# A change to a kernel

A Trainium2 kernel in raw Bass. Each change is traced through the code before it is run; then its result is given, and at the end why.

## The inputs

From the reference program:

~~~python
kernel_name = 'mk_dlrm_tower_d1_rec_r8_8f3510'
~~~

The reference program's inputs, by name, type and shape:

~~~text
dense_ctx: float32 [1024, 16]
ids: int32 [1024, 32]
tbl_0: float32 [1000, 32]
tbl_1: float32 [125000, 32]
tbl_2: float32 [125000, 32]
tbl_3: float32 [12500, 32]
tbl_4: float32 [12500, 32]
tbl_5: float32 [1000, 32]
tbl_6: float32 [1000, 32]
tbl_7: float32 [1250, 32]
tbl_8: float32 [12500, 32]
tbl_9: float32 [12500, 32]
tbl_10: float32 [12500, 32]
tbl_11: float32 [1000, 32]
tbl_12: float32 [12500, 32]
tbl_13: float32 [1000, 32]
tbl_14: float32 [1000, 32]
tbl_15: float32 [12500, 32]
tbl_16: float32 [125000, 32]
tbl_17: float32 [1250, 32]
tbl_18: float32 [125000, 32]
tbl_19: float32 [1250, 32]
tbl_20: float32 [1250, 32]
tbl_21: float32 [12500, 32]
tbl_22: float32 [1000, 32]
tbl_23: float32 [12500, 32]
tbl_24: float32 [1000, 32]
tbl_25: float32 [1250, 32]
tbl_26: float32 [125000, 32]
tbl_27: float32 [1000, 32]
tbl_28: float32 [125000, 32]
tbl_29: float32 [1250, 32]
tbl_30: float32 [1250, 32]
tbl_31: float32 [1250, 32]
W_top1: float32 [272, 512]
b_top1: float32 [512]
W_top2: float32 [512, 256]
b_top2: float32 [256]
W_top3: float32 [256, 1]
L0_rec_filter_0: float32 [1, 1024, 128]
L0_rec_filter_1: float32 [1, 4096, 128]
~~~

## The kernel

This version passes the check below. Lines that stand in the diff are not repeated here, as marked.

~~~python
from contextlib import ExitStack
import numpy as np
import concourse.bass as bass
from concourse import mybir
ALU = mybir.AluOpType
ACT = mybir.ActivationFunctionType
AX = mybir.AxisListType
F32 = mybir.dt.float32
F32R = mybir.dt.float32r
I32 = mybir.dt.int32
P = 128
B, F, D, N = 1024, 32, 32, 128
GROUPS = B // P
CPG = 8
DPC = D // CPG
COLS = DPC * P
CHUNKS = GROUPS * CPG
# ... lines 18 to 32 stand in the diff
    if s < HEAD:
        return s + PER - HEAD
    k, j = divmod(s - HEAD, PER)
    return j + 2 if k == LAST else j
def decode(s):
    j = place(s)
# ... lines 39 to 89 stand in the diff
        zsum = sb("zsum", [P, 2, B])
        wt1_sb = sb("wt1_sb", [P, 2, H1])
        wt1d_sb = sb("wt1d_sb", [DENSE, H1])
        wt2_sb = sb("wt2_sb", [P, H1 // P, H2])
        wt3_sb = sb("wt3_sb", [P, H2 // P])
        bt1_sb = sb("bt1_sb", [P, H1 // P])
# ... lines 96 to 110 stand in the diff
        y_sb = ring[0:1, 6 * 512:8 * 512]
        ids_in, f1_in, f0_in, const_in, tower_in = (
# ... lines 113 to 141 stand in the diff
            sp.dma_start(wt3_sb[:], wt3).then_inc(tower_in, 16)
# ... lines 143 to 148 stand in the diff
        @block.gpsimd
        def _(pool):
            def load_ids(g):
                nc.gpsimd.tensor_copy(ids_now[:], ids_sb[:, g, :] if isinstance(g, int)
                                      else ids_sb[:, bass.ds(g, 1), :].rearrange("p a f -> p (a f)")
                                      ).then_inc(ids_ready, 1)
                pool.wait_ge(ids_ready, g + 1)
            def gather(f):
# ... lines 157 to 188 stand in the diff
                        gather(f)
            pool.wait_ge(ids_in, 16)
# ... lines 191 to 225 stand in the diff
            def store_e4(c):
                act.wait_ge(e4_spread, c + 1)
                nc.scalar.activation(e4[:], misc[:], ACT.Copy).then_inc(e4_ready, 1)
            def round_16(c):
                act.wait_ge(p16_ready, c + 1)
                if not (isinstance(c, int) and c == 0):
                    act.wait_ge(acc0_done, c)
# ... lines 233 to 302 stand in the diff
                    if half:
                        act.wait_ge(y_sum, 1)
                    nc.scalar.activation(h2[:, m], acc1[:, m], ACT.Relu,
                                         bias=bt2_sb[:, m:m + 1]).then_inc(h2_ready, 1)
                act.wait_ge(y_sum, half + 1)
                nc.scalar.activation(y_sb[:, 512 * half:512 * (half + 1)], acc0[0:1, :],
                                     ACT.Copy).then_inc(y_ready, 1)
        @block.vector
        def _(dve):
            def product(s, n):
                layer, c, item = decode(s)
# ... lines 314 to 339 stand in the diff
                    dve.wait_ge(x16_ready, c)
                nc.vector.tensor_tensor(p16[:], misc[:], e4[:], ALU.mult).then_inc(p16_ready, 1)
            def lo_16(c):
                dve.wait_ge(x16_hi, c + 1)
                nc.vector.tensor_tensor(x16[F:2 * F], p16[F:2 * F], x16[F:2 * F].bitcast(F32),
                                        ALU.subtract).then_inc(x16_ready, 1)
            def zslice(layer, g):
# ... lines 347 to 356 stand in the diff
                z = zslice(1, g)
                nc.vector.scalar_tensor_tensor(out=z, in0=acc1[:, parity], scalar=0.0, in1=z,
                                               op0=ALU.max, op1=ALU.add).then_inc(z1_added, 1)
            def iteration(k, base=None):
# ... lines 361 to 382 stand in the diff
            dve.wait_ge(split_hi, 1)
            nc.vector.tensor_tensor(f16[2 * F:3 * F], w0a_raw[2 * F:3 * F, 4, :],
                                    f16[2 * F:3 * F].bitcast(F32), ALU.subtract).then_inc(split_lo, 1)
            nc.vector.memset(f16[3 * F:4 * F].bitcast(F32), 0.0).then_inc(split_lo, 1)
            dve.wait_ge(split_hi, 2)
            nc.vector.tensor_tensor(f0l[:], w0a_raw[:, 0:4, :], f0h[:].bitcast(F32),
                                    ALU.subtract).then_inc(split_lo, 1)
            dve.wait_ge(split_hi, 3)
            nc.vector.tensor_tensor(f1l[:], w1_raw, f1h[:].bitcast(F32),
                                    ALU.subtract).then_inc(split_lo, 1)
            dve.wait_ge(consts_ready, 2)
# ... lines 394 to 410 stand in the diff
                iteration(1, i)
# ... lines 412 to 419 stand in the diff
            for half in range(2):
                for layer in range(2):
                    gs = slice(half * GROUPS // 2, (half + 1) * GROUPS // 2)
                    nc.vector.tensor_reduce(
                        zsum[:, layer, 512 * half:512 * (half + 1)].rearrange("p (g b) -> p g b", b=P),
                        zacc[:, layer, gs, :].rearrange("p g (d b) -> p g b d", b=P),
                        AX.X, ALU.add).then_inc(z_ready, 1)
        @block.tensor
# ... lines 428 to 464 stand in the diff
                pe.matmul(acc0[:], f16[:], x16[:], start=False, stop=True).then_inc(acc0_done, 1)
            def turn(c):
                pe.wait_ge(staged, c + 1)
# ... lines 468 to 474 stand in the diff
                pe.wait_ge(est_ready, c + 1)
                pe.matmul(misc[:], shift[:, 5], est[:, parity], start=True,
                          stop=True).then_inc(e4_spread, 1)
# ... lines 478 to 484 stand in the diff
                    products(s, n)
# ... lines 486 to 515 stand in the diff
                iteration(0, i)
# ... lines 517 to 523 stand in the diff
                for m in range(H1 // P):
# ... lines 525 to 531 stand in the diff
                              stop=True).then_inc(h1_sum, 1)
                for m in range(H2 // P):
                    if half:
                        pe.wait_ge(h2_ready, m + 1)
                    for t in range(H1 // P):
                        if m == 0:
                            pe.wait_ge(h1_ready, 4 * half + t + 1)
                        mm = pe.matmul(acc1[:, m], wt2_sb[:, t, m * P:(m + 1) * P], h1[:, t],
                                       start=(t == 0), stop=(t == H1 // P - 1))
                    mm.then_inc(h2_sum, 1)
                if half:
                    pe.wait_ge(y_ready, 1)
                for t in range(H2 // P):
                    pe.wait_ge(h2_ready, 2 * half + t + 1)
                    mm = pe.matmul(acc0[0:1, :], wt3_sb[:, t:t + 1], h2[:, t],
# ... lines 547 to 562 stand in the diff
    from concourse.bass_utils import run_bass_kernel_spmd
    x = {k: np.asarray(v) for k, v in inputs.items()}
    f0 = x["L0_rec_filter_0"][0].reshape(F, F, N)
    f = np.arange(F)
    w0a = np.zeros((P, 5, N), np.float32)
    w0b = np.zeros((P, 4, N), np.float32)
    for s in range(16):
        r = slice((s % 4) * F, (s % 4 + 1) * F)
        w0a[r, s // 4] = f0[f, (f + s) % F]
        if s:
# ... lines 573 to 579 stand in the diff
        "dense_t": np.ascontiguousarray(x["dense_ctx"].T),
        "wt1": x["W_top1"][:2 * N], "wt1d": x["W_top1"][2 * N:], "wt2": x["W_top2"],
        "wt3": np.ascontiguousarray(x["W_top3"].reshape(H2 // P, P).T),
        "bt1": np.ascontiguousarray(x["b_top1"].reshape(H1 // P, P).T),
        "bt2": np.ascontiguousarray(x["b_top2"].reshape(H2 // P, P).T),
    }
    arrays = {f"in_{k}": np.ascontiguousarray(v) for k, v in arrays.items()}
    nc = bacc.Bacc("TRN2", target_bir_lowering=False, num_devices=1)
    ap = {k: nc.dram_tensor(k, v.shape, mybir.dt.from_np(v.dtype), kind="ExternalInput").ap()
          for k, v in arrays.items()}
    out = nc.dram_tensor("out", (B,), F32, kind="ExternalOutput").ap()
    build(nc, [ap[f"in_tbl_{i}"] for i in range(F)], ap["in_ids"], ap["in_w0a"], ap["in_w0b"],
          ap["in_w1"], ap["in_consts"], ap["in_dense_t"], ap["in_wt1"], ap["in_wt1d"], ap["in_wt2"],
          ap["in_wt3"], ap["in_bt1"], ap["in_bt2"], out)
    r = run_bass_kernel_spmd(nc, [arrays], core_ids=[0])
    return r.results[0]["out"].reshape(B, 1)
~~~

## The check

Each version is built for the chip and then run in the instruction-level simulator with its race detector on. The run must end, and the outputs must be finite and agree with the reference within bounds. A version can fail by a data race, a semaphore race, a deadlock, NaN or inf, wrong values, a read of memory that it has not written, or a refusal by the build. The simulator fills memory that was never written with NaN and refuses most reads of bytes that still belong to an earlier tile.

## Change 1, to the kernel above

~~~diff
--- before.py
+++ after.py
@@ -18,15 +18,18 @@
 LAST = CHUNKS - 1
 TILES0 = 4
 DENSE, H1, H2 = 16, 512, 256
-PAIRS = F // 2
-HALF = PAIRS // 2
+HPT, MPT = 4, 32
+HG, MG = F // HPT, N // MPT
+PAIRS = HG * MG // 2
+EARLY, LATE = 4, 12
 PER = 2 + PAIRS
-HEAD = 2 + HALF
+HEAD = 2 + EARLY
 STEPS = CHUNKS * PER
 AHEAD = 4
 DELTA = 2
-SPREADS, PRODS, HIS, LOS = 2, 4, 6, 4
-DVE_SUBS = (1, 4, 6, 9, 12, 14, 17)
+BANKS, PRODS, HIS, LOS = 4, 6, 4, 4
+POOL, DVE, FULL = range(3)
+KIND = [{"P": POOL, "D": DVE, "F": FULL}[x] for x in "PDPFPFPDFPPFPDFPFP"]
 def place(s):
     if s < 2:
         return s
@@ -39,51 +42,73 @@
     k = -1 if s < HEAD else (s - HEAD) // PER
     if j < 2:
         return 0, k + 1, j
-    if j < 2 + HALF:
-        return 1, k, j - 2 + HALF
-    return 1, k + 1, j - 2 - HALF
-def on_dve(s):
-    return place(s) in DVE_SUBS
-DVE_PER = len(DVE_SUBS)
-POOL_PER = PER - DVE_PER
-DVE_BEFORE = [0]
+    if j < 2 + LATE:
+        return 1, k, j - 2 + EARLY
+    return 1, k + 1, j - 2 - LATE
+def kind(s):
+    return KIND[place(s)]
+BEFORE = [[0, 0, 0]]
 for _s in range(STEPS):
-    DVE_BEFORE.append(DVE_BEFORE[-1] + on_dve(_s))
-def dve_before(s):
-    return DVE_BEFORE[s]
-def pool_before(s):
-    return s - DVE_BEFORE[s]
+    BEFORE.append([c + (kind(_s) == x) for x, c in enumerate(BEFORE[-1])])
+RATE = [KIND.count(x) for x in range(3)]
+SPLIT_RATE = RATE[POOL] + RATE[DVE]
+def before(s, x):
+    return BEFORE[s][x]
+def split_before(s):
+    return BEFORE[s][POOL] + BEFORE[s][DVE]
+def split_step(i):
+    s = i
+    while split_before(s + 1) <= i:
+        s += 1
+    return s
+BANK, FREED = [], []
+_last, _n = {}, 0
+for _s in range(STEPS):
+    _layer, _, _item = decode(_s)
+    _w = 2 if _layer == 0 else 1
+    if _layer == 1 and _item % 2:
+        BANK.append(BANK[-1])
+        FREED.append(None)
+    else:
+        BANK.append(_n % BANKS)
+        FREED.append(max((_last.get((_n + x) % BANKS, -1) for x in range(_w))))
+        _n += _w
+    for _x in range(_w):
+        _last[BANK[-1] + _x] = _s
 def last_step(chunk):
-    return HEAD + PER * chunk + (1 if chunk < LAST else -1) + HALF
+    return HEAD + PER * chunk + (1 if chunk < LAST else -1) + LATE
+FULL_ITEMS = [(j - 2 + EARLY if j < 2 + LATE else j - 2 - LATE) for j in range(2, PER) if KIND[j] == FULL]
 def build(nc, tables, ids, w0a, w0b, w1, consts, dense_t, wt1, wt1d, wt2, wt3, bt1, bt2, out):
     with ExitStack() as ctx:
         def sb(name, shape, dt=F32):
             return ctx.enter_context(nc.sbuf_tensor(name, shape, dt))
         def sem(name):
             return ctx.enter_context(nc.semaphore(name))
-        spread = ctx.enter_context(nc.psum_tensor("spread", [P, SPREADS, 2, COLS], F32))
+        espread = ctx.enter_context(nc.psum_tensor("espread", [P, BANKS, COLS], F32))
         acc1 = ctx.enter_context(nc.psum_tensor("acc1", [P, 2, COLS], F32))
         acc0 = ctx.enter_context(nc.psum_tensor("acc0", [P, COLS], F32))
         misc = ctx.enter_context(nc.psum_tensor("misc", [P, COLS], F32))
         prod = sb("prod", [P, PRODS, 2, COLS])
         hi = sb("hi", [P, HIS, 2, COLS], F32R)
         lo = sb("lo", [P, LOS, 2, COLS], F32R)
-        f1h = sb("f1h", [P, F, N], F32R)
-        f1l = sb("f1l", [P, F, N], F32R)
+        f1h = sb("f1h", [P, HG * MG, N], F32R)
+        f1l = sb("f1l", [P, HG * MG, N], F32R)
+        f1 = sb("f1", [P, len(FULL_ITEMS), 2, N])
         f0h = sb("f0h", [P, TILES0, N], F32R)
         f0l = sb("f0l", [P, TILES0, N], F32R)
         f16 = sb("f16", [P, N], F32R)
-        pick = sb("pick", [P, F, P], F32R)
+        pick = sb("pick", [P, HG, P], F32R)
         shift = sb("shift", [P, 6, P], F32R)
         ident = sb("ident", [P, P])
         ids_sb = sb("ids_sb", [P, GROUPS, F], I32)
         ids_now = sb("ids_now", [P, F], I32)
         rows = sb("rows", [P, F, D])
-        emb = sb("emb", [P, 2 * CPG, DPC, 2 * F], F32R)
-        stage = sb("stage", [P, DPC, 2, 2 * F])
+        emb = sb("emb", [P, 2, F, D])
+        stage = sb("stage", [P, DPC, 4, F], F32R)
         est = sb("est", [P, 2, COLS], F32R)
         e4 = sb("e4", [P, COLS])
-        c0 = sb("c0", [P, 2, COLS])
+        c0 = sb("c0", [P, COLS])
+        cspread = sb("cspread", [P, 2, MG, COLS])
         p16 = sb("p16", [P, COLS])
         x16 = sb("x16", [P, COLS], F32R)
         zacc = sb("zacc", [P, 2, GROUPS, COLS])
@@ -96,15 +121,15 @@
         bt2_sb = sb("bt2_sb", [P, H2 // P])
         dense_sb = sb("dense_sb", [DENSE, B])
         raw = zacc[:].rearrange("p a g c -> p (a g c)")
-        w1_raw = raw[:, 0:F * N].rearrange("p (h n) -> p h n", n=N)
+        w1_raw = raw[:, 0:HG * MG * N].rearrange("p (t n) -> p t n", n=N)
         at = F * N
         w0a_raw = raw[:, at:at + 5 * N].rearrange("p (t n) -> p t n", n=N)
         at += 5 * N
         w0b_raw = raw[:, at:at + 4 * N].rearrange("p (t n) -> p t n", n=N)
         at += 4 * N
-        pick_raw = raw[:, at:at + F]
-        at += F
-        shift_raw = raw[:, at:at + 6 * P].rearrange("p (t n) -> p t n", n=P)
+        const_raw = raw[:, at:at + (HG + 6) * P]
+        pick_raw = const_raw[:, 0:HG * P].rearrange("p (t n) -> p t n", n=P)
+        shift_raw = const_raw[:, HG * P:].rearrange("p (t n) -> p t n", n=P)
         ring = prod[:].rearrange("p a b c -> p (a b c)")
         h1 = ring[:, 0:4 * 512].rearrange("p (m c) -> p m c", c=512)
         h2 = ring[:, 4 * 512:6 * 512].rearrange("p (m c) -> p m c", c=512)
@@ -113,29 +138,38 @@
             sem(x) for x in ("ids_in", "f1_in", "f0_in", "const_in", "tower_in"))
         split_hi, f0_sum, split_lo, consts_ready, cleared = (
             sem(x) for x in ("split_hi", "f0_sum", "split_lo", "consts_ready", "cleared"))
-        ids_ready, gathered, emb_hi, emb_ready = (
-            sem(x) for x in ("ids_ready", "gathered", "emb_hi", "emb_ready"))
-        staged, turned, est_ready, e4_spread, e4_ready = (
-            sem(x) for x in ("staged", "turned", "est_ready", "e4_spread", "e4_ready"))
+        ids_ready, gathered, emb_ready = (sem(x) for x in ("ids_ready", "gathered", "emb_ready"))
+        stage_zero, stage_hi, staged, turned, est_ready, e4_spread, e4_ready = (
+            sem(x) for x in ("stage_zero", "stage_hi", "staged", "turned", "est_ready", "e4_spread", "e4_ready"))
         spread_ready, prod_ready, hi_ready, lo_pool, lo_dve, step_done = (
             sem(x) for x in ("spread_ready", "prod_ready", "hi_ready", "lo_pool", "lo_dve", "step_done"))
         s16_spread, p16_ready, x16_hi, x16_ready, acc0_done, c0_ready = (
             sem(x) for x in ("s16_spread", "p16_ready", "x16_hi", "x16_ready", "acc0_done", "c0_ready"))
+        cspread_in = [sem("cspread_in_even"), sem("cspread_in_odd")]
         z0_added, z1_added, z_ready = (sem(x) for x in ("z0_added", "z1_added", "z_ready"))
         h1_sum, h1_ready, h2_sum, h2_ready, y_sum, y_ready, stored = (
             sem(x) for x in ("h1_sum", "h1_ready", "h2_sum", "h2_ready", "y_sum", "y_ready", "stored"))
+        CSPREAD = 16 * MG * HPT
+        TOWER_IN = 16 * (len(FULL_ITEMS) + 7)
         def two(ap):
             return ap.unsqueeze(1).to_broadcast([P, 2, COLS])
+        def emb_chunk(c):
+            g = c // CPG
+            if isinstance(c, int):
+                return emb[:, g % 2, :, c % CPG * DPC:(c % CPG + 1) * DPC].rearrange("p f d -> p d f")
+            return emb[:, bass.ds(g % 2, 1), :, bass.ds((c % CPG) * DPC, DPC)].rearrange(
+                "p a f d -> p d (a f)")
         block = ctx.enter_context(nc.Block())
         @block.sync
         def _(sp):
             sp.dma_start(ids_sb[:], ids.rearrange("(g p) f -> p g f", p=P)).then_inc(ids_in, 16)
-            sp.dma_start(raw[:, F * N + 9 * N:F * N + 9 * N + F + 6 * P],
-                         consts[:, 0:F + 6 * P]).then_inc(const_in, 16)
-            sp.dma_start(ident[:], consts[:, F + 6 * P:]).then_inc(const_in, 16)
+            sp.dma_start(const_raw, consts[:, 0:(HG + 6) * P]).then_inc(const_in, 16)
+            sp.dma_start(ident[:], consts[:, (HG + 6) * P:]).then_inc(const_in, 16)
             sp.dma_start(w0a_raw, w0a).then_inc(f0_in, 16)
             sp.dma_start(w0b_raw, w0b).then_inc(f0_in, 16)
             sp.dma_start(w1_raw, w1).then_inc(f1_in, 16)
+            for i, item in enumerate(FULL_ITEMS):
+                sp.dma_start(f1[:, i], w1[:, 2 * item:2 * item + 2]).then_inc(tower_in, 16)
             sp.dma_start(wt1_sb[:], wt1.rearrange("(t p) n -> p t n", p=P)).then_inc(tower_in, 16)
             sp.dma_start(wt1d_sb[:], wt1d).then_inc(tower_in, 16)
             sp.dma_start(wt2_sb[:], wt2.rearrange("(t p) n -> p t n", p=P)).then_inc(tower_in, 16)
@@ -143,6 +177,17 @@
             sp.dma_start(bt1_sb[:], bt1).then_inc(tower_in, 16)
             sp.dma_start(bt2_sb[:], bt2).then_inc(tower_in, 16)
             sp.dma_start(dense_sb[:], dense_t).then_inc(tower_in, 16)
+            def spread_c0(c, parity):
+                sp.wait_ge(c0_ready, c + 1)
+                for mg in range(MG):
+                    for r in range(HPT):
+                        sp.dma_start(cspread[MPT * r:MPT * (r + 1), parity, mg, :],
+                                     c0[MPT * mg:MPT * (mg + 1), :]).then_inc(cspread_in[parity], 16)
+            spread_c0(0, 0)
+            spread_c0(1, 1)
+            with sp.Fori(0, (CHUNKS - 2) // 2) as i:
+                for c in (2, 3):
+                    spread_c0(i * 2 + c, c % 2)
             sp.wait_ge(y_ready, 2)
             sp.dma_start(out.unsqueeze(0), y_sb).then_inc(stored, 16)
             sp.wait_ge(stored, 16)
@@ -157,32 +202,25 @@
                 nc.gpsimd.indirect_dma_start(
                     rows[:, f, :], None, tables[f],
                     bass.IndirectOffsetOnAxis(ap=ids_now[:, f:f + 1], axis=0)).then_inc(gathered, 16)
-            def split_rows(g, parity, first=False):
+            def keep_rows(g, parity):
                 pool.wait_ge(gathered, (g + 1) * (16 * F))
-                if not first:
+                if not (isinstance(g, int) and g < 2):
                     pool.wait_ge(staged, (g - 1) * CPG)
-                src = rows[:].rearrange("p f d -> p d f")
-                if isinstance(parity, int):
-                    half = emb[:, CPG * parity:CPG * (parity + 1), :, :]
-                else:
-                    half = emb[:, bass.ds(parity * CPG, CPG), :, :]
-                half = half.rearrange("p c d x -> p (c d) x")
-                nc.gpsimd.tensor_copy(half[:, :, 0:F], src).then_inc(emb_hi, 1)
-                pool.wait_ge(emb_hi, g + 1)
-                nc.gpsimd.tensor_tensor(half[:, :, F:2 * F], src, half[:, :, 0:F].bitcast(F32),
-                                        ALU.subtract).then_inc(emb_ready, 1)
-                pool.wait_ge(emb_ready, g + 1)
+                half = emb[:, parity] if isinstance(parity, int) else \
+                    emb[:, bass.ds(parity, 1)].rearrange("p a f d -> p (a f) d")
+                nc.gpsimd.dma_start(half, rows[:]).then_inc(emb_ready, 16)
             def sub(s, base=None, per=0):
                 def n(rate, const):
                     return const if base is None else base * (rate * per) + const
-                pool.wait_ge(hi_ready, n(PER, s + 1))
-                if s >= LOS:
-                    pool.wait_ge(step_done, n(PER, s + 1 - LOS))
-                nc.gpsimd.tensor_tensor(lo[:, s % LOS], prod[:, s % PRODS],
-                                        hi[:, s % HIS].bitcast(F32), ALU.subtract).then_inc(lo_pool, 1)
+                i = split_before(s)
+                pool.wait_ge(hi_ready, n(SPLIT_RATE, i + 1))
+                if i >= LOS:
+                    pool.wait_ge(step_done, n(PER, split_step(i - LOS) + 1))
+                nc.gpsimd.tensor_tensor(lo[:, i % LOS], prod[:, s % PRODS],
+                                        hi[:, i % HIS].bitcast(F32), ALU.subtract).then_inc(lo_pool, 1)
             def iteration(k, fields, base=None, per=0):
-                js = range(HALF if k == LAST else PER)
-                mine = [s for s in (HEAD + k * PER + j for j in js) if not on_dve(s)]
+                js = range(LATE if k == LAST else PER)
+                mine = [s for s in (HEAD + k * PER + j for j in js) if kind(s) == POOL]
                 for i, s in enumerate(mine):
                     sub(s, base, per)
                     for f in fields[len(fields) * i // len(mine):len(fields) * (i + 1) // len(mine)]:
@@ -191,35 +229,33 @@
             load_ids(0)
             for f in range(F):
                 gather(f)
-            split_rows(0, 0, first=True)
+            keep_rows(0, 0)
+            pool.wait_ge(emb_ready, 16)
             load_ids(1)
             for s in range(HEAD):
-                if not on_dve(s):
+                if kind(s) == POOL:
                     sub(s)
-            for k in range(6):
-                iteration(k, range(6 * k, min(6 * k + 6, F)))
-            split_rows(1, 1, first=True)
+            for k in range(5):
+                iteration(k, range(F * k // 5, F * (k + 1) // 5))
+            keep_rows(1, 1)
+            iteration(5, range(0))
             with pool.Fori(0, GROUPS - 2) as i:
+                pool.wait_ge(emb_ready, i * 16 + 32)
                 load_ids(i + 2)
                 for m in range(CPG):
-                    fields = range(5 * m, min(5 * m + 5, F))
-                    iteration(6 + m, fields, i, CPG)
-                split_rows(i + 2, i % 2)
+                    iteration(6 + m, range(F * m // 7, F * (m + 1) // 7) if m < 7 else range(0), i, CPG)
+                    if m == 6:
+                        keep_rows(i + 2, i % 2)
             for k in range(6 + CPG * (GROUPS - 2), CHUNKS):
                 iteration(k, range(0))
         @block.scalar
         def _(act):
-            def stage_chunk(c, ring_at, group):
-                act.wait_ge(emb_ready, group + 1)
-                if not (isinstance(c, int) and c == 0):
+            def stage_chunk(c):
+                static = isinstance(c, int)
+                act.wait_ge(emb_ready, (c // CPG + 1) * 16)
+                if not (static and c == 0):
                     act.wait_ge(turned, c)
-                src = emb[:].bitcast(F32).rearrange("p a d x -> p (a d x)")
-                size = DPC * 2 * F
-                src = (src[:, bass.ds(ring_at * size, size)] if not isinstance(ring_at, int)
-                       else src[:, ring_at * size:(ring_at + 1) * size])
-                src = src.rearrange("p (d x) -> p d x", d=DPC)
-                nc.scalar.activation(stage[:], src.unsqueeze(2).to_broadcast([P, DPC, 2, 2 * F]),
-                                     ACT.Copy).then_inc(staged, 1)
+                nc.scalar.activation(stage[:, :, 0, :], emb_chunk(c), ACT.Copy).then_inc(stage_hi, 1)
             def store_est(c, parity):
                 act.wait_ge(turned, c + 1)
                 nc.scalar.activation(est[:, parity], misc[:], ACT.Copy).then_inc(est_ready, 1)
@@ -233,70 +269,73 @@
                 nc.scalar.activation(x16[:], p16[:], ACT.Copy).then_inc(x16_hi, 1)
             def relu_c0(c, parity, used=None):
                 act.wait_ge(acc0_done, c + 1)
+                if not (isinstance(c, int) and c == 0):
+                    act.wait_ge(z0_added, c + 1)
+                    act.wait_ge(cspread_in[1 - parity], ((c - 1) // 2 + 1) * (16 * MG * HPT))
                 if used is not None:
                     act.wait_ge(prod_ready, used)
-                nc.scalar.activation(c0[:, parity], acc0[:], ACT.Relu).then_inc(c0_ready, 1)
+                nc.scalar.activation(c0[:], acc0[:], ACT.Relu).then_inc(c0_ready, 1)
             def round_step(s, n):
+                if kind(s) == FULL:
+                    return
+                i = split_before(s)
                 act.wait_ge(prod_ready, n(PER, s + 1))
-                if s >= HIS:
-                    act.wait_ge(step_done, n(PER, s + 1 - HIS))
-                nc.scalar.activation(hi[:, s % HIS], prod[:, s % PRODS], ACT.Copy).then_inc(hi_ready, 1)
+                if i >= HIS:
+                    act.wait_ge(step_done, n(PER, split_step(i - HIS) + 1))
+                nc.scalar.activation(hi[:, i % HIS], prod[:, s % PRODS], ACT.Copy).then_inc(hi_ready, 1)
             def iteration(k, base=None):
                 def n(rate, const):
                     return const if base is None else base * (rate * 2) + const
-                for j in range(HALF if k == LAST else PER):
+                for j in range(LATE if k == LAST else PER):
                     s = HEAD + k * PER + j
                     round_step(s, n)
                     j = place(s)
                     if j == 2 and k < LAST:
                         round_16(n(1, k + 1))
-                    if j == 5 and k + 2 < CHUNKS:
-                        c = n(1, k + 2)
-                        stage_chunk(c, c % (2 * CPG), c // CPG)
+                    if j == 7 and k + 2 < CHUNKS:
+                        stage_chunk(n(1, k + 2))
                     if j == 6 and k < LAST:
                         relu_c0(n(1, k + 1), (k + 1) % 2, n(PER, last_step(k - 1) + 1))
-                    if j == 9 and k + 2 < CHUNKS:
+                    if j == 12 and k + 2 < CHUNKS:
                         store_est(n(1, k + 2), k % 2)
-                    if j == 12 and k + 2 < CHUNKS:
+                    if j == 15 and k + 2 < CHUNKS:
                         store_e4(n(1, k + 2))
             def static(rate, const):
                 return const
             act.wait_ge(const_in, 32)
             nc.scalar.activation(shift[:], shift_raw, ACT.Copy).then_inc(consts_ready, 1)
-            nc.scalar.activation(pick[:], pick_raw.unsqueeze(2).to_broadcast([P, F, P]),
-                                 ACT.Copy).then_inc(consts_ready, 1)
+            nc.scalar.activation(pick[:], pick_raw, ACT.Copy).then_inc(consts_ready, 1)
             act.wait_ge(f0_in, 32)
             nc.scalar.activation(f16[:], w0a_raw[:, 4, :], ACT.Copy).then_inc(split_hi, 1)
             act.wait_ge(f0_sum, 1)
             nc.scalar.activation(f0h[:], w0a_raw[:, 0:4, :], ACT.Copy).then_inc(split_hi, 1)
             act.wait_ge(f1_in, 16)
             nc.scalar.activation(f1h[:], w1_raw, ACT.Copy).then_inc(split_hi, 1)
-            stage_chunk(0, 0, 0)
+            stage_chunk(0)
             store_est(0, 0)
             store_e4(0)
-            stage_chunk(1, 1, 0)
+            stage_chunk(1)
             round_step(0, static)
             round_step(1, static)
             round_16(0)
             relu_c0(0, 0)
+            store_est(1, 1)
             for s in range(2, HEAD):
                 round_step(s, static)
-                if s == 3:
-                    store_est(1, 1)
-                if s == 5:
+                if s == 2:
                     store_e4(1)
             with act.Fori(0, (CHUNKS - 2) // 2) as i:
                 iteration(0, i)
                 iteration(1, i)
             iteration(LAST - 1)
             iteration(LAST)
-            act.wait_ge(tower_in, 16 * 7)
+            act.wait_ge(tower_in, TOWER_IN)
             for half in range(2):
                 for m in range(H1 // P):
                     act.wait_ge(h1_sum, 4 * half + m + 1)
                     if half:
                         act.wait_ge(h2_sum, 2)
-                    nc.scalar.activation(h1[:, m], spread[:, m // 2, m % 2], ACT.Relu,
+                    nc.scalar.activation(h1[:, m], espread[:, m], ACT.Relu,
                                          bias=bt1_sb[:, m:m + 1]).then_inc(h1_ready, 1)
                 for m in range(H2 // P):
                     act.wait_ge(h2_sum, 2 * half + m + 1)
@@ -314,26 +353,33 @@
                 dve.wait_ge(spread_ready, n(PER, s + 1))
                 if s >= PRODS:
                     old = s - PRODS
-                    if on_dve(old):
-                        dve.wait_ge(lo_dve, n(DVE_PER, dve_before(old) + 1))
-                    else:
-                        dve.wait_ge(lo_pool, n(POOL_PER, pool_before(old) + 1))
+                    used, rate = {POOL: (lo_pool, RATE[POOL]), DVE: (lo_dve, RATE[DVE]),
+                                  FULL: (step_done, PER)}[kind(old)]
+                    count = old if kind(old) == FULL else before(old, kind(old))
+                    dve.wait_ge(used, n(rate, count + 1))
                 if layer == 0:
                     if item == 0:
                         dve.wait_ge(e4_ready, n(1, c + 1))
-                    other = e4[:]
+                    a, b = espread[:, BANK[s]:BANK[s] + 2], two(e4[:])
                 else:
                     if item == 0:
-                        dve.wait_ge(c0_ready, n(1, c + 1))
-                    other = c0[:, c % 2]
-                nc.vector.tensor_tensor(prod[:, s % PRODS], spread[:, s % SPREADS], two(other),
-                                        ALU.mult).then_inc(prod_ready, 1)
+                        dve.wait_ge(cspread_in[c % 2], n(CSPREAD // 2, CSPREAD * (c // 2 + 1)))
+                    mg = 2 * (item % 2)
+                    a, b = two(espread[:, BANK[s]]), cspread[:, c % 2, mg:mg + 2]
+                nc.vector.tensor_tensor(prod[:, s % PRODS], a, b, ALU.mult).then_inc(prod_ready, 1)
             def sub(s, n):
-                dve.wait_ge(hi_ready, n(PER, s + 1))
-                if s >= LOS:
-                    dve.wait_ge(step_done, n(PER, s + 1 - LOS))
-                nc.vector.tensor_tensor(lo[:, s % LOS], prod[:, s % PRODS],
-                                        hi[:, s % HIS].bitcast(F32), ALU.subtract).then_inc(lo_dve, 1)
+                if kind(s) != DVE:
+                    return
+                i = split_before(s)
+                dve.wait_ge(hi_ready, n(SPLIT_RATE, i + 1))
+                if i >= LOS:
+                    dve.wait_ge(step_done, n(PER, split_step(i - LOS) + 1))
+                nc.vector.tensor_tensor(lo[:, i % LOS], prod[:, s % PRODS],
+                                        hi[:, i % HIS].bitcast(F32), ALU.subtract).then_inc(lo_dve, 1)
+            def stage_lo(c):
+                dve.wait_ge(stage_hi, c + 1)
+                nc.vector.tensor_tensor(stage[:, :, 1, :], emb_chunk(c), stage[:, :, 0, :].bitcast(F32),
+                                        ALU.subtract).then_inc(staged, 1)
             def product_16(c):
                 dve.wait_ge(s16_spread, c + 1)
                 if not (isinstance(c, int) and c == 0):
@@ -347,10 +393,11 @@
                 if isinstance(g, int):
                     return zacc[:, layer, g, :]
                 return zacc[:, layer, bass.ds(g, 1), :].rearrange("p a c -> p (a c)")
-            def add_z0(c, parity, g):
+            def add_z0(c, g):
+                dve.wait_ge(c0_ready, c + 1)
                 dve.wait_ge(z0_added, c + 1)
                 z = zslice(0, g)
-                nc.vector.tensor_tensor(z, c0[:, parity], z, ALU.add).then_inc(z0_added, 1)
+                nc.vector.tensor_tensor(z, c0[:], z, ALU.add).then_inc(z0_added, 1)
             def add_z1(c, parity, g, done):
                 dve.wait_ge(step_done, done)
                 dve.wait_ge(z1_added, c + 1)
@@ -361,22 +408,24 @@
                 def n(rate, const):
                     return const if base is None else base * (rate * 2) + const
                 c = n(1, k)
-                for j in range(HALF if k == LAST else PER):
+                for j in range(LATE if k == LAST else PER):
                     s = HEAD + k * PER + j
                     product(s, n)
-                    if on_dve(s - DELTA):
-                        sub(s - DELTA, n)
+                    sub(s - DELTA, n)
                     j = place(s)
                     if j == 2 and k < LAST:
                         product_16(n(1, k + 1))
                     if j == 4 and k < LAST:
                         lo_16(n(1, k + 1))
-                    if j == 7:
-                        add_z0(c, k % 2, c // CPG)
-                    if j == 15:
+                    if j == 9 and k < LAST:
+                        add_z0(n(1, k + 1), n(1, k + 1) // CPG)
+                    if j == 11 and k + 2 < CHUNKS:
+                        stage_lo(n(1, k + 2))
+                    if j == 17:
                         add_z1(c, k % 2, c // CPG, n(PER, last_step(k) + 1))
             def static(rate, const):
                 return const
+            nc.vector.memset(stage[:, :, 2:4, :].bitcast(F32), 0.0).then_inc(stage_zero, 1)
             dve.wait_ge(f0_in, 32)
             nc.vector.tensor_tensor(w0a_raw[:, 0:4, :], w0a_raw[:, 0:4, :], w0b_raw,
                                     ALU.add).then_inc(f0_sum, 1)
@@ -394,17 +443,18 @@
             dve.wait_ge(split_lo, 4)
             nc.vector.memset(zacc[:, 0], 0.0).then_inc(z0_added, 1)
             nc.vector.memset(zacc[:, 1], 0.0).then_inc(z1_added, 1)
+            stage_lo(0)
             product(0, static)
             product(1, static)
             product_16(0)
-            if on_dve(0):
-                sub(0, static)
-            if on_dve(1):
-                sub(1, static)
+            sub(0, static)
+            sub(1, static)
             lo_16(0)
+            add_z0(0, 0)
+            stage_lo(1)
             for s in range(2, HEAD):
                 product(s, static)
-                if s - DELTA >= 2 and on_dve(s - DELTA):
+                if s - DELTA >= 2:
                     sub(s - DELTA, static)
             with dve.Fori(0, (CHUNKS - 2) // 2) as i:
                 iteration(0, i)
@@ -412,8 +462,7 @@
             iteration(LAST - 1)
             iteration(LAST)
             for s in range(STEPS - DELTA, STEPS):
-                if on_dve(s):
-                    sub(s, static)
+                sub(s, static)
             add_z1(LAST, LAST % 2, GROUPS - 1, STEPS)
             dve.wait_ge(z0_added, CHUNKS + 1)
             dve.wait_ge(z1_added, CHUNKS + 1)
@@ -428,37 +477,49 @@
         def _(pe):
             def spread_step(s, n):
                 layer, c, item = decode(s)
-                if s >= SPREADS:
-                    pe.wait_ge(prod_ready, n(PER, s + 1 - SPREADS))
+                if FREED[s] is None:
+                    return
+                if FREED[s] >= 0:
+                    pe.wait_ge(prod_ready, n(PER, FREED[s] + 1))
                 if layer == 0 and item == 0:
                     pe.wait_ge(est_ready, n(1, c + 1))
-                for i in range(2):
-                    lhs = shift[:, 2 * item + i] if layer == 0 else pick[:, 2 * item + i]
-                    mm = pe.matmul(spread[:, s % SPREADS, i], lhs, est[:, c % 2], start=True, stop=True)
-                mm.then_inc(spread_ready, 1)
+                if layer == 0:
+                    pe.matmul(espread[:, BANK[s]], shift[:, 2 * item], est[:, c % 2],
+                              start=True, stop=True)
+                    pe.matmul(espread[:, BANK[s] + 1], shift[:, 2 * item + 1], est[:, c % 2],
+                              start=True, stop=True).then_inc(spread_ready, 1)
+                else:
+                    pe.matmul(espread[:, BANK[s]], pick[:, item // 2], est[:, c % 2],
+                              start=True, stop=True).then_inc(spread_ready, 2)
                 if layer == 0 and item == 1:
                     pe.wait_ge(e4_ready, n(1, c + 1))
                     pe.matmul(misc[:], shift[:, 4], est[:, c % 2], start=True,
                               stop=True).then_inc(s16_spread, 1)
             def products(s, n):
                 layer, c, item = decode(s)
-                if on_dve(s):
-                    pe.wait_ge(lo_dve, n(DVE_PER, dve_before(s) + 1))
+                x = kind(s)
+                if x == FULL:
+                    pe.wait_ge(prod_ready, n(PER, s + 1))
                 else:
-                    pe.wait_ge(lo_pool, n(POOL_PER, pool_before(s) + 1))
+                    pe.wait_ge(lo_dve if x == DVE else lo_pool, n(RATE[x], before(s, x) + 1))
                 if layer == 0 and item == 0 and not (s < HEAD):
                     pe.wait_ge(c0_ready, n(1, c))
                 if layer == 1 and item == 0 and not (s < HEAD):
                     pe.wait_ge(z1_added, n(1, c))
                 wh, wl = (f0h, f0l) if layer == 0 else (f1h, f1l)
                 acc = acc0[:] if layer == 0 else acc1[:, c % 2]
+                q = split_before(s)
                 for i in range(2):
                     w = 2 * item + i
-                    h, l = hi[:, s % HIS, i], lo[:, s % LOS, i]
+                    stop = layer == 1 and w == HG * MG - 1
+                    if x == FULL:
+                        mm = pe.matmul(acc, f1[:, FULL_ITEMS.index(item), i], prod[:, s % PRODS, i],
+                                       start=(w == 0), stop=stop)
+                        continue
+                    h, l = hi[:, q % HIS, i], lo[:, q % LOS, i]
                     pe.matmul(acc, wl[:, w], h, start=(w == 0), stop=False)
                     pe.matmul(acc, wh[:, w], l, start=False, stop=False)
-                    mm = pe.matmul(acc, wh[:, w], h, start=False,
-                                   stop=(layer == 1 and w == F - 1))
+                    mm = pe.matmul(acc, wh[:, w], h, start=False, stop=stop)
                 mm.then_inc(step_done, 1)
             def products_16(c):
                 pe.wait_ge(x16_ready, c + 1)
@@ -468,7 +529,7 @@
                 if not (isinstance(c, int) and c == 0):
                     pe.wait_ge(p16_ready, c)
                 for d in range(DPC):
-                    src = stage[:, d].rearrange("p r x -> p (r x)")
+                    src = stage[:, d].bitcast(F32).rearrange("p r x -> p (r x)")
                     t = pe.transpose(misc[:, d * P:(d + 1) * P], src, ident[:])
                 t.then_inc(turned, 1)
             def spread_e4(c, parity):
@@ -478,7 +539,7 @@
             def iteration(k, base=None):
                 def n(rate, const):
                     return const if base is None else base * (rate * 2) + const
-                for j in range(HALF if k == LAST else PER):
+                for j in range(LATE if k == LAST else PER):
                     s = HEAD + k * PER + j
                     if s + AHEAD < STEPS:
                         spread_step(s + AHEAD, n)
@@ -486,30 +547,30 @@
                     j = place(s)
                     if j == 2 and k < LAST:
                         products_16(n(1, k + 1))
-                    if j == 5 and k + 2 < CHUNKS:
+                    if j == 8 and k + 2 < CHUNKS:
                         turn(n(1, k + 2))
-                    if j == 8 and k + 2 < CHUNKS:
+                    if j == 11 and k + 2 < CHUNKS:
                         spread_e4(n(1, k + 2), k % 2)
             def static(rate, const):
                 return const
             pe.wait_ge(const_in, 32)
             pe.wait_ge(consts_ready, 2)
+            pe.wait_ge(stage_zero, 1)
             turn(0)
             spread_e4(0, 0)
             spread_step(0, static)
             spread_step(1, static)
+            pe.wait_ge(tower_in, TOWER_IN)
             pe.wait_ge(split_hi, 3)
             pe.wait_ge(split_lo, 4)
             products(0, static)
             products(1, static)
             products_16(0)
+            turn(1)
             for s in range(2, 2 + AHEAD):
                 spread_step(s, static)
+            spread_e4(1, 1)
             for s in range(2, HEAD):
-                if s == 3:
-                    turn(1)
-                if s == 5:
-                    spread_e4(1, 1)
                 spread_step(s + AHEAD, static)
                 products(s, static)
             with pe.Fori(0, (CHUNKS - 2) // 2) as i:
@@ -517,7 +578,7 @@
                 iteration(1, i)
             iteration(LAST - 1)
             iteration(LAST)
-            pe.wait_ge(tower_in, 16 * 7)
+            pe.wait_ge(tower_in, TOWER_IN)
             for half in range(2):
                 cols = slice(512 * half, 512 * (half + 1))
                 pe.wait_ge(z_ready, 2 * half + 2)
@@ -525,7 +586,7 @@
                     ms = slice(m * P, (m + 1) * P)
                     if half:
                         pe.wait_ge(h1_ready, m + 1)
-                    o = spread[:, m // 2, m % 2]
+                    o = espread[:, m]
                     pe.matmul(o, wt1_sb[:, 0, ms], zsum[:, 0, cols], start=True, stop=False)
                     pe.matmul(o, wt1_sb[:, 1, ms], zsum[:, 1, cols], start=False, stop=False)
                     pe.matmul(o, wt1d_sb[:, ms], dense_sb[:, cols], start=False,
@@ -547,16 +608,14 @@
                                    start=(t == 0), stop=(t == H2 // P - 1))
                 mm.then_inc(y_sum, 1)
 def layout_constants():
-    k = np.arange(P)
-    out = np.zeros((P, F + 7 * P), np.float32)
-    half = k < 2 * F
-    out[:, :F] = (k[:, None] % F == np.arange(F)[None, :]) & half[:, None]
-    col = np.arange(P)
-    for t in range(6):
-        s = 4 * t + col // F if t < 4 else np.full(P, 16 if t == 4 else 0)
-        src = (col % F + s) % F
-        out[:, F + t * P:F + (t + 1) * P] = (k[:, None] % F == src[None, :]) & half[:, None]
-    out[:, F + 6 * P:] = np.eye(P)
+    k, col = np.arange(P), np.arange(P)
+    takes = [HPT * hg + col // MPT for hg in range(HG)]
+    takes += [(col % F + 4 * t + col // F) % F for t in range(TILES0)]
+    takes += [(col % F + 16) % F, col % F]
+    out = np.zeros((P, (HG + 7) * P), np.float32)
+    for t, f in enumerate(takes):
+        out[:, t * P:(t + 1) * P] = (k[:, None] % F == f[None, :]) & (k[:, None] < 2 * F)
+    out[:, (HG + 6) * P:] = np.eye(P)
     return out
 def kernel(**inputs):
     import concourse.bacc as bacc
@@ -573,7 +632,8 @@
             w0b[r, s // 4] = f0[(f + s) % F, f]
     for r in range(4):
         w0a[r * F:(r + 1) * F, 4] = f0[f, (f + 16) % F]
-    w1 = np.ascontiguousarray(x["L0_rec_filter_1"][0].reshape(F, N, N).transpose(1, 0, 2))
+    w1 = x["L0_rec_filter_1"][0].reshape(HG, HPT, MG, MPT, N).transpose(1, 3, 0, 2, 4)
+    w1 = w1.reshape(P, HG * MG, N)
     arrays = {f"tbl_{i}": x[f"tbl_{i}"] for i in range(F)}
     arrays |= {
         "ids": x["ids"], "w0a": w0a, "w0b": w0b, "w1": w1, "consts": layout_constants(),
~~~

### Trace

1. Hunks in order.
 - Constants: HPT, MG, EARLY=4, LATE=12, BANKS=4, PRODS=6, HIS=LOS=4, KIND. New tables BEFORE, BANK, FREED, FULL_ITEMS.
 - Buffers: `espread`, `f1`, F32 `emb`, `stage` with four sub-rows, single `c0`, `cspread`; raw views.
 - Semaphores: `stage_zero`, `stage_hi`, the `cspread_in` pair; `emb_hi` goes.
 - SP: f1 loads, `spread_c0`. Pool: `keep_rows` DMA, split-indexed `sub`.
 - ACT: `stage_chunk`, `relu_c0`, `round_step`. DVE: `product`, `stage_lo`, `add_z0`.
 - PE: `spread_step`, `products`, turn positions. Host: constants and w1 layout.

2. Space. In floats per partition, prod grows 2048, hi shrinks 2048, f1 adds 1536, pick loses 3072, emb loses 2048, c0 loses 512, cspread adds 4096; stage stays 512. The sum is 0. The printed shapes total 52008 floats = 208032 B against about 212800 B usable, so it fits. PSUM is 4+2+1+1 = 8 banks. Raw ends at 5248+14*128 = 7040 of 8192.

3. Step order. HEAD=6: steps 0,1 are layer 0; steps 2..5 are items 0..3 of chunk 0. In iteration k, j=0,1 are layer 0 of k+1, j=2..13 items 4..15 of k, j=14..17 items 0..3 of k+1. LAST has 12 steps; 6+63*18+12 = 1152 = STEPS.

4. Do banks repeat in the loop? A period uses 2*2+8 = 12 banks, a multiple of 4. Steps 0,1 take 0-1 and 2-3; steps 2,4 take banks 0,1; step 6 takes 2-3, step 7 takes 0-1. FREED: s10→6, s28→24; s12→7, s30→25; s16→9, s34→27; s24→19, s42→37. Each pair differs by 18. A layer 0 pair always starts even, so `BANK[s]+1` stays inside. An odd item updates `_last`, so a bank is not rewritten before both products read it.

5. Does `spread_ready` stay in step? The even item does `.then_inc(spread_ready, 2)` and the odd one returns early; DVE waits s+1, met for both. The Trainium skill states compute increments as 1, which makes the 2 the oddest call, but no printed line shows a refusal.

6. Split rings. P has 9 places, D 3 (1,7,13), F 6 (3,5,8,11,14,16). Twelve splits per period, 12%4=0, and 18%6=0 for prod; both fit the two-chunk and eight-chunk loops. Head splits are steps 0,1,3,5, so s=6 is split 4 and waits for step 0; s=24 waits for step 18. s=7→1, s=25→19; s=8→3, s=26→21. Prod reuse: s=6 frees on Pool count 1, s=24 on count 10 (before(18,POOL)=9). FULL slots free on `step_done`. Consistent.

7. FULL items are [5,7,10,13,0,2], and `TOWER_IN` is 16*13 for 6+7 loads. Item 0 is FULL, so `start=(w == 0)` is its first f32 matmul; item 15 is D and carries stop. PE waits TOWER_IN before any products.

8. Layer 1 mapping: `pick[:, item // 2]` puts field 4*hg+p//32 on partition p. The DMA puts c0 row 32*mg+p%32 there. w1 is transposed to (HPT,MPT,HG,MG), index 4*hg+mg = 2*item+i with mg=2*(item%2)+i. These agree.

9. Can c0 or cspread be overwritten early? relu_c0(c) waits z0_added ≥ c+1 (memset plus adds 0..c-1) and `cspread_in[1 - parity]` for c-1: c=1 waits 256 on even, c=2 waits 256 on odd. For cspread parity, chunk c+2 follows `used`, prod_ready ≥ last_step(c)+1, item 15 of c. SP waits `c0_ready` c+1. So a parity semaphore gets its next 256 only after DVE passed the former wait. Sixteen DMAs of 16 give 256 and the full total is waited for, as the Trainium skill's DMA page demands. n(128, …) gives 256 per loop trip. Closed.

10. Staging. stage_hi waits emb_ready and turned ≥ c; stage_lo waits stage_hi; turn waits staged; zeros by `stage_zero`. est[k%2]: its last spread, j=12, is issued at PE j=8 before `turn(k+2)` in that same j; the skill says matmuls complete in order, and store_est waits turned. misc: turn waits p16_ready; spread_e4 waits est_ready; s16 waits e4_ready. e4 is rewritten only after e4_spread, itself behind p16_ready.

11. Does turn at PE j=8 hang against stage_lo at DVE j=11? At the turn PE has spread through j=12 and finished products through 8. DVE product(11) needs slot j=5, FULL, done; product(10) needs Pool's 4; add_z0 at j=9 needs relu at ACT j=6, fed by products_16 at j=2. ACT stage_chunk at j=7 waits the previous turn. All reachable. spread_e4 at j=11 needs store_est at ACT 12, round(12) needing step 6 and product(12). Spread j=1 of the next period at PE j=15 needs store_e4, round(15) needing step 9. Open.

12. The closest FREED: s=25 frees on product 23, PE having finished 20; product 23 needs step 17. s=26 frees on 24, PE having finished 21; add_z1 between needs step_done 20. Head: s=7 frees on product 5, no prod reuse yet; s=8 frees on product 6, needing e4(1), stored in head after turn(1). No cycle.

13. Pool: keep_rows(1) waits gathered 1024, the next load waits emb_ready 32 before overwriting rows. keep_rows(i+2) waits staged (i+1)*8, the half's last chunk; staged follows both emb readers. Chunk 16 is first staged at k=14, the copy issued at k=12. `emb_chunk` merges (a f) with a=1, strides 1024 and 32, legal.

14. End: LAST skips j=17, the final add_z1 waits 1152. z0_added reaches 65. h1 enters prod after h1_sum, behind all PE reads; espread is reused after z_ready.

15. Forecast: no fault found. The riskiest access is the DMA overwrite of cspread, closed by `act.wait_ge(prod_ready, used)` ahead of `c0_ready`. The remaining doubt is the increment of 2 and expression handling in the builder.

Verdict before the run: it passes the check (chance of passing: 85 in 100).

### Result

The version passed the check.

## Why change 1 passed

A near version deadlocked:

~~~text
DeadlockException: Deadlock detected!
simulate(): machine quiescent with 21 timeline(s) still parked — deadlock:
  Core 0: PE waits for ACT, ACT waits for PE.
  The program has branches, so an instruction said to be still to come may never run.
  Core 0: PE is stuck at I-2401 (Matmult, kernel.py:488): est_ready (Sem117) is 1 and must be >= 2. ACT I-1464 (Activation, kernel.py:261) would add 1, but ACT is stuck at it; 2 more instructions would add to it.
  Core 0: ACT is stuck at I-1464 (Activation, kernel.py:261): turned (Sem116) is 1 and must be >=
~~~

From that version to this one:

~~~diff
--- before.py
+++ after.py
@@ -296,5 +296,5 @@
                         stage_chunk(n(1, k + 2))
                     if j == 6 and k < LAST:
-                        relu_c0(n(1, k + 1), (k + 1) % 2, n(PER, last_step(k - 1) + 1) if k else None)
+                        relu_c0(n(1, k + 1), (k + 1) % 2, n(PER, last_step(k - 1) + 1))
                     if j == 12 and k + 2 < CHUNKS:
                         store_est(n(1, k + 2), k % 2)
@@ -320,9 +320,8 @@
             round_16(0)
             relu_c0(0, 0)
+            store_est(1, 1)
             for s in range(2, HEAD):
                 round_step(s, static)
-                if s == 3:
-                    store_est(1, 1)
-                if s == 5:
+                if s == 2:
                     store_e4(1)
             with act.Fori(0, (CHUNKS - 2) // 2) as i:
@@ -568,11 +567,9 @@
             products(1, static)
             products_16(0)
+            turn(1)
             for s in range(2, 2 + AHEAD):
                 spread_step(s, static)
+            spread_e4(1, 1)
             for s in range(2, HEAD):
-                if s == 3:
-                    turn(1)
-                if s == 5:
-                    spread_e4(1, 1)
                 spread_step(s + AHEAD, static)
                 products(s, static)
~~~

The tight place is the head of PE's stream. The change sets `HEAD = 2 + EARLY`, which is 6, and `AHEAD` is 4. At s=2, `spread_step(s + AHEAD, static)` is therefore already step 6, which is layer 0, item 0 of chunk 1, and it waits `est_ready` for 2. Step 7, one trip later, waits `e4_ready` for 2.

The passing version issues `turn(1)` before the head spreads and `spread_e4(1, 1)` before the head loop. ACT runs `store_est(1, 1)` right after `relu_c0(0, 0)`, and `store_e4(1)` at s=2. `turn(1)` needs `staged` at 2, which `stage_lo(1)` supplies ahead of product 2, and `p16_ready` at 1 from `product_16(0)`.

The near version kept `turn(1)` at s=3, behind that wait. Its message shows the pair: PE I-2401 needs `est_ready` 2 while it is 1, and ACT I-1464 waits on `turned`, at 1. By the code that wait is for 2, and only the blocked PE could raise it.

The `relu_c0` edit takes no part: at j=6 `round_step` has already waited a higher `prod_ready`. The deciding rule comes from the code: an engine's stream cannot pass a wait whose producer depends on a later instruction of that stream. The message confirms it.

On a chip. No chip run of this version is shown, and a pass in the simulator leaves that open.

The trace in hindsight. Steps 11 and 12 came nearest to the deciding place, testing loop waits against what PE had finished. Step 12 noted e4(1) "stored in head after turn(1)" but never tested the tightest wait, step 6's `est_ready` of 2, issued when s=2. The space sum, bank repeats, split indices and `cspread_in` totals recount correctly. Step 11 ended "Open"; the pass settles that for this build and simulator. It also settles step 5's doubt about the increment of 2 and step 13's merged view, which was called legal without a rule, as far as builder and simulator go. Step 9's `used` wait holds but is redundant in the loop, because `round_step` at j=6 already waits a later `prod_ready`.

To carry over. When a change shortens a prologue but keeps its lookahead, recompute which step the first prefetch reaches. Check that everything its waits need is issued earlier in that engine's stream.
